# A change to a kernel

A Trainium2 kernel in Tile. Each change is traced through the code before it is run; then its result is given, and at the end why.

## The inputs

From the reference program:

~~~python
kernel_name = 'mk_seq_preln_d4_jaxref_r8_30f0a4'
~~~

The reference program's inputs, by name, type and shape:

~~~text
L0_attn_x: float32 [16, 256, 128]
L0_attn_gamma: float32 [128]
L0_attn_w_q: float32 [128, 1024]
L0_attn_w_kv: float32 [128, 2048]
L0_attn_null_kv: float32 [16, 4, 64]
L0_attn_q_scale: float32 [64]
L0_attn_k_scale: float32 [64]
L0_attn_w_out: float32 [1024, 128]
L0_ffn_w1: float32 [128, 512]
L0_ffn_b1: float32 [512]
L0_ffn_w2: float32 [512, 128]
L0_ffn_b2: float32 [128]
L1_attn_Wc_down: float32 [128, 64]
L1_attn_Wq_up: float32 [64, 128]
L1_attn_Wkv_up: float32 [64, 16]
L1_attn_Wc_proj: float32 [128, 128]
L1_ffn_w1_w: float32 [512, 128]
L1_ffn_w1_s: float32 [512]
L1_ffn_w2_w: float32 [512, 128]
L1_ffn_w2_s: float32 [512]
L1_ffn_h1_w: float32 [512, 512]
L1_ffn_h1_s: float32 [512]
L1_ffn_h2_w: float32 [512, 512]
L1_ffn_h2_s: float32 [512]
L1_ffn_w3_w: float32 [128, 512]
L1_ffn_w3_s: float32 [128]
L2_attn_W_qkv: float32 [128, 3072]
L2_attn_b_qkv: float32 [3072]
L2_attn_W_out: float32 [1024, 128]
L2_attn_b_out: float32 [128]
L2_ffn_gate_w: float32 [8, 128]
L2_ffn_gate_b: float32 [8]
L2_ffn_w1: float32 [8, 512, 128]
L2_ffn_b1: float32 [8, 512]
L2_ffn_w2: float32 [8, 128, 512]
L2_ffn_b2: float32 [8, 128]
L3_attn_w_in: float32 [384, 128]
L3_attn_b_in: float32 [384]
L3_attn_w_out: float32 [128, 128]
L3_attn_b_out: float32 [128]
L3_ffn_W_r: float32 [128, 128]
L3_ffn_W_k: float32 [128, 128]
L3_ffn_W_v: float32 [128, 128]
L3_ffn_mu_r: float32 [128]
L3_ffn_mu_k: float32 [128]
~~~

## The kernel

This version passes the check below. Parts that the changes do not touch are left out, as marked.

~~~python
import math
from contextlib import ExitStack
import concourse.bass as bass
import concourse.tile as tile
from concourse import mybir
# ... lines 6 to 12 stand in the diff
P = 128
B, T, D = 16, 256, 128
NH = 16
NEG = -1.0e30
LN_EPS = 1e-5
# ... lines 18 to 24 stand in the diff
    ("f0b2", 128), ("f1s3", 128), ("a2bo", 128),
    ("gb", 8), ("a3bv", 128), ("a3bo", 128),
]
WA0 = [("qkv", 3072), ("out", 1024), ("w1", 512), ("w2", 512), ("down", 128), ("proj", 128)]
# ... lines 29 to 35 stand in the diff
    for name, n in spec:
        at[name] = (o, o + n)
        o += n
# ... lines 39 to 50 stand in the diff
    pso = ctx.enter_context(tc.tile_pool(name="ps_o", bufs=1, space=PSUM))
    def bank(pool, tag):
        return pool.tile([P, 512], F32, tag=tag, name=tag)
    xg = []
    for g in range(8):
        t = xp.tile([P, 4, D], F32, tag=f"x{g}", name=f"x{g}")
        nc.sync.dma_start(out=t, in_=x_in[2 * g:2 * g + 2].rearrange("b (c p) d -> p (b c) d", p=P))
        xg.append(t)
        if g == 0:
# ... lines 60 to 72 stand in the diff
    nc.scalar.dma_start(out=nk_raw, in_=nullk.rearrange("r (j d) -> r j d", d=64))
    nv_sb = cp.tile([P, 8, 32], F32, tag="nv", name="nv_sb")
    nc.scalar.dma_start(out=nv_sb, in_=nullv.rearrange("r (c n) -> r c n", n=32))
    r_at, nr = _offsets(ROWS)
    row_sb = cp.tile([P, nr], F32, tag="rows", name="row_sb")
    nc.scalar.dma_start(out=row_sb, in_=rows.broadcast_to([P, nr]))
    wl_at, nl = _offsets(WLAT)
    wl = cp.tile([P, nl], F32, tag="wlat", name="wl")
# ... lines 81 to 89 stand in the diff
    def row(name):
        a, z = r_at[name]
        return row_sb[:, a:z]
    def row_over(name, n):
        return row(name).unsqueeze(1).broadcast_to([P, n, r_at[name][1] - r_at[name][0]])
    ident = cp.tile([P, P], F32, tag="ident", name="ident")
    make_identity(nc, ident)
    mhalf = cp.tile([P, 1], F32, tag="mhalf", name="mhalf")
# ... lines 98 to 103 stand in the diff
    for g in range(4):
        for edge, fill in ((0, 1.0), (8, 0.0)):
            nc.gpsimd.affine_select(out=owner, in_=owner, compare_op=ALU.is_ge, fill=fill,
                                    base=32 * g + edge - 1, pattern=[[8, 4]], channel_multiplier=-1)
    def causal(tag, window):
        m = cp.tile([P, 384], F32, tag=tag, name=tag)
        nc.gpsimd.memset(m, 0.0)
        nc.gpsimd.affine_select(out=m[:, 0:128], in_=m[:, 0:128], compare_op=ALU.is_ge, fill=NEG,
                                base=0, pattern=[[-1, 128]], channel_multiplier=1)
        nc.gpsimd.affine_select(out=m[:, 128:384], in_=m[:, 128:384], compare_op=ALU.is_ge, fill=NEG,
                                base=128, pattern=[[-1, 256]], channel_multiplier=1)
        if window:
            nc.gpsimd.affine_select(out=m[:, 128:384], in_=m[:, 128:384], compare_op=ALU.is_ge,
                                    fill=NEG, base=0, pattern=[[1, 256]], channel_multiplier=-1)
        return m
    load_ns = {"act": 0.0, "dve": 0.0}
    def act(out_ap, in_ap, func, n, **kw):
        load_ns["act"] += n / 1.2 + 70 + (93 if "accum_out" in kw else 0)
        return nc.scalar.activation(out_ap, in_ap, func, **kw)
    def dve(n):
        load_ns["dve"] += n * 1.04 + 70
    def evac(out_ap, in_ap, n=512):
        if load_ns["act"] + n / 1.2 <= load_ns["dve"] + n * 1.04:
            load_ns["act"] += n / 1.2 + 60
            nc.scalar.copy(out_ap, in_ap)
        else:
            dve(n)
            nc.vector.tensor_copy(out_ap, in_ap)
    def rsqrt(t, n):
        nc.gpsimd.tensor_tensor(t, t, mhalf[:t.shape[0]].broadcast_to([t.shape[0], n]), ALU.pow)
    def ln_stats(src, nt, times=1):
        tiles = ln_tiles()
        ln_part(src, tiles, 0, nt, times)
        return tiles
    def ln_tiles():
        return (lnp.tile([P, 4, 6], F32, tag="ln_st", name="ln_st", bufs=3),
                lnp.tile([P, 4, 2], F32, tag="ln_mv", name="ln_mv", bufs=3),
                lnp.tile([P, 4], F32, tag="ln_rs", name="ln_rs", bufs=3))
    def ln_part(src, tiles, first, nt, times=1):
        st, mv, rs = tiles
        s = slice(first, first + nt)
        for i in range(first, first + nt):
            nc.vector.bn_stats(st[:, i, :], src[:, i, :])
            nc.vector.bn_aggr(mv[:, i, :], st[:, i, :])
            dve(200)
        if times == 1:
            nc.gpsimd.tensor_scalar(rs[:, s], mv[:, s, 1], LN_EPS, 1.0, ALU.add, ALU.mult)
        else:
            nc.gpsimd.tensor_scalar(rs[:, s], mv[:, s, 1], 1.0 + LN_EPS, LN_EPS * LN_EPS, ALU.mult, ALU.add)
        rsqrt(rs[:, s], nt)
    def ln_apply(src, nt, tiles):
        xn = lnp.tile([P, 4, D], F32, tag="ln_xn", name="ln_xn")
        ln_apply_part(src, xn, tiles, 0, nt)
        return xn
    def ln_apply_part(src, xn, tiles, first, nt):
        _, mv, rs = tiles
        for i in range(first, first + nt):
            nc.vector.tensor_scalar(xn[:, i, :], src[:, i, :], mv[:, i, 0:1], rs[:, i:i + 1],
                                    ALU.subtract, ALU.mult)
            dve(180)
    def layernorm(src, nt, times=1):
        return ln_apply(src, nt, ln_stats(src, nt, times))
    def transposed(xn, nt):
        ps = bank(pst, "t")
        for i in range(nt):
            nc.tensor.transpose(ps[:, i * P:(i + 1) * P], xn[:, i, :], ident)
        return ps
    def mm(o, lhsT, rhs, start=True, stop=True, **kw):
        nc.tensor.matmul(o, lhsT, rhs, start=start, stop=stop, **kw)
# ... lines 173 to 177 left out
    def to_xnT(pool, xn, nt, gamma=None, bufs=None):
        ps = transposed(xn, nt)
        xnT = pool.tile([P, nt * P], F32, tag="xnT", name="xnT", bufs=bufs)
        if gamma is not None:
            act(xnT, ps[:, 0:nt * P], AF.Copy, nt * P, scale=gamma)
        else:
            evac(xnT, ps[:, 0:nt * P], nt * P)
        return xnT
    def run(prep, finish, scores, first, second, late, turn, products, nu, lag=2, beside=None):
        state, units, ends = {}, {}, []
        total = B * nu
        for _ in prep(0, state.setdefault(0, {})):
# ... lines 190 to 229 left out
    def counted(n):
        def mark(f):
            f.steps = n
            return f
        return mark
# ... lines 235 to 247 left out
        return dict(u=u, st=st, s=banks, probs=probs, sums=sums, rs=rs, nm={})
    def wide_late(widths, after=None):
        def late(unit, before, k):
            pair, un = (0, unit) if k == 3 else (1, before) if k == 1 else (0, None)
            if un is None:
                return
            c = slice(pair * 4, pair * 4 + 4)
            nc.vector.reciprocal(un["rs"][:, c], un["sums"][:, c])
            dve(4)
            for j in range(2):
                pr = un["probs"][:, 2 * pair + j, :]
                for qc, (a, z) in enumerate(widths):
                    i = (2 * pair + j) * 2 + qc
                    nc.gpsimd.tensor_scalar(pr[:, a:z], pr[:, a:z], un["rs"][:, i:i + 1], 1.0, ALU.mult, ALU.mult)
            if pair == 1 and after is not None:
                after(un)
        return late
# ... lines 265 to 271 left out
    def wide_products(pool, un, blocks, bufs):
        u, tiles, pT = un["u"], un["st"], un["pT"]
        if u == 0:
            tiles["OT"] = pool.tile([P, 8, 256], F32, tag="OT", name="OT", bufs=bufs)
        V, OT = tiles["V"], tiles["OT"]
        o_ps = bank(pso, "o")
        for pair in range(2):
            for k, (kc, q0, at) in enumerate(blocks):
                for j in range(2):
                    hj = 2 * pair + j
                    h = 4 * u + hj
                    mm(o_ps[j * 64:j * 64 + 64, pair * 256 + q0:pair * 256 + 256], V[:, kc, h * 64:(h + 1) * 64],
                       pT[:, hj, at:at + 256 - q0], k == 0 and pair == 0, k == len(blocks) - 1,
                       skip_group_check=True)
        evac(OT[:, 2 * u:2 * u + 2, :], o_ps.rearrange("p (c q) -> p c q", c=2))
    def wide_out(b, tiles, w_out, more=None):
        y = bank(pst, "t")
        OT = tiles["OT"]
        for qc in range(2):
            for c in range(8):
                mm(y[:, qc * P:(qc + 1) * P], OT[:, c, qc * P:(qc + 1) * P], w_out[:, c * D:(c + 1) * D],
                   c == 0, c == 7 and more is None)
            if more is not None:
                more(y, qc)
        tok_major_add(b, y)
# ... lines 297 to 311 left out
        return dict(u=u, st=st, s=s, probs=probs, nm={})
# ... lines 313 to 326 left out
    def narrow_turn(pool, un, k):
        if k == 0:
            un["pT"] = pool.tile([P, 4, 512], F32, tag="pT", name="pT", bufs=1)
        t = bank(pst, "t")
        for g in range(4):
            nc.tensor.transpose(t[:, g * P:(g + 1) * P], un["probs"][:, g, k * P:(k + 1) * P], ident)
        evac(un["pT"][:, k, :], t)
    def narrow_products(pool, un):
        u, st, pT = un["u"], un["st"], un["pT"]
# ... lines 336 to 373 left out
    def narrow_out3(b, st, w_out):
        y = bank(pst, "t")
        for qc in range(2):
            mm(y[:, qc * P:(qc + 1) * P], st["yT"][:, qc * P:(qc + 1) * P], w_out)
        tok_major_add(b, y)
    with tc.tile_pool(name="a0c", bufs=1) as ac, tc.tile_pool(name="a0", bufs=2) as ap:
# ... lines 380 to 382 left out
        nc.gpsimd.iota(dist, pattern=[[1, 258]], base=-130, channel_multiplier=-1,
                       allow_small_or_imprecise_dtypes=True)
        nc.gpsimd.affine_select(out=dist, in_=dist, compare_op=ALU.is_ge, fill=NEG, base=130,
                                pattern=[[-1, 258]], channel_multiplier=1)
        bias = ac.tile([P, NH, 258], F32, tag="bias", name="bias")
# ... lines 388 to 447 left out
            def values(k):
                i, c = divmod(k, 2)
                ps = bank(pst, "t")
                mm(ps, xnT[:, i * P:(i + 1) * P], wqkv[:, 2048 + c * 512:2048 + (c + 1) * 512])
                evac(V[:, i, c * 512:(c + 1) * 512], ps)
            def turned(n, c):
                i, which = divmod(n, 2)
                t = bank(pst, "t")
                for k in range(4):
                    nc.tensor.transpose(t[:, k * P:(k + 1) * P], raws[n][:, (4 * c + k) * P:(4 * c + k + 1) * P], ident)
                t3 = t.rearrange("p (c q) -> p c q", c=4)
                if which == 0:
                    evac(QT[:, 4 * c:4 * c + 4, i * P:(i + 1) * P], t3)
                else:
                    act(KT[:, 4 * c:4 * c + 4, 2 + i * P:2 + (i + 1) * P], t3, AF.Copy, 540, scale=kqs)
# ... lines 463 to 498 left out
                nc.gpsimd.tensor_copy(un["st"]["pn"][:, qc, 4 * un["u"]:4 * un["u"] + 4, :], un["probs"][:, :, a:a + 2])
# ... lines 500 to 514 left out
    with tc.tile_pool(name="f0", bufs=2) as fp:
        o1, o2 = w0_at["w1"][0], w0_at["w2"][0]
        for g in range(8):
# ... lines 518 to 520 left out
            hT = fp.tile([P, 4, 512], F32, tag="hT", name="hT")
# ... lines 522 to 531 left out
    with tc.tile_pool(name="a1c", bufs=1) as ac, tc.tile_pool(name="a1", bufs=2) as ap, \
            tc.tile_pool(name="f1", bufs=1) as fp:
# ... lines 534 to 543 left out
        def prep(b, st):
            stats = ln_stats(x_of(b), 2)
            yield
            xn = ln_apply(x_of(b), 2, stats)
            yield
            xnT = to_xnT(ap, xn, 2)
# ... lines 550 to 573 left out
        at = {k: a for k, (a, _) in w1_at.items()}
# ... lines 575 to 579 left out
        def feed_forward(g, beside, base):
            x, kept = xg[g], {}
            def put(i, f):
                beside.setdefault(base + i, []).append(f)
            def stats(i):
                if i == 0:
                    kept["ln"] = ln_tiles()
                ln_part(x, kept["ln"], i, 2)
            def apply(i):
                if i == 0:
                    kept["xn"] = lnp.tile([P, 4, D], F32, tag="ln_xn", name="ln_xn")
                ln_apply_part(x, kept["xn"], kept["ln"], i, 2)
            def turned():
                kept["xnT"] = to_xnT(fp, kept["xn"], 4)
            def gated(c):
                if c == 0:
                    kept["h"] = fp.tile([P, 4, 512], F32, tag="hT", name="hT")
                xnT = kept["xnT"]
# ... lines 598 to 603 left out
                nc.vector.scalar_tensor_tensor(th, th, 1.0, pa, ALU.add, ALU.mult)
                nc.vector.scalar_tensor_tensor(kept["h"][:, c, :], pb, s12[:, c:c + 1], th, ALU.mult, ALU.mult)
                dve(512)
                dve(512)
            def hidden(name, src, u):
                if u == 0:
                    kept[name] = fp.tile([P, 4, 512], F32, tag=name, name=name)
                o, half = divmod(u, 2)
                if half == 0:
                    kept["ps"] = bank(pss, "s")
                ps = kept["ps"]
                for c in (2 * half, 2 * half + 1):
                    a = at[name] + c * 512 + o * P
                    mm(ps, w1[:, a:a + P], kept[src][:, c, :], c == 0, c == 3)
                if half == 1:
                    evac(kept[name][:, o, :], ps)
            def gelus(name, s):
                for o in range(4):
                    act(kept[name][:, o, :], kept[name][:, o, :], AF.Gelu, 512, scale=vec(s, o))
                load_ns["act"] += 2600
            def down(i):
                if i == 0:
                    kept["y"] = bank(pss, "s")
                for c in range(4):
                    a = at["w3"] + c * D
                    mm(kept["y"][:, i * P:(i + 1) * P], kept["h2"][:, c, i * P:(i + 1) * P], w1[:, a:a + D],
                       c == 0, c == 3)
                if i == 3:
                    ys = fp.tile([P, 4, D], F32, tag="ys", name="ys", bufs=2)
                    nc.vector.tensor_tensor(ys, kept["y"].rearrange("p (c d) -> p c d", d=D), row_over("f1s3", 4),
                                            ALU.mult)
                    dve(512)
                    nc.gpsimd.tensor_tensor(x, x, ys, ALU.add)
            put(0, lambda: stats(0))
            put(1, lambda: stats(2))
            put(4, lambda: apply(0))
            put(5, lambda: apply(2))
            put(6, turned)
            for c in range(4):
                put(9 + c, lambda c=c: gated(c))
            for u in range(8):
                put(14 + u, lambda u=u: hidden("h1", "h", u))
                put(25 + u, lambda u=u: hidden("h2", "h1", u))
            put(22.5, lambda: gelus("h1", "f1h1"))
            put(33.5, lambda: gelus("h2", "f1h2"))
            for i in range(4):
                put(36 + i // 2, lambda i=i: down(i))
        beside = {}
        for g in range(8):
            feed_forward(g, beside, 24 * g + 35)
        run(prep, (lambda b, st: narrow_out1(ap, b, st), lambda b, st: narrow_out2(ap, b, st),
                   lambda b, st: narrow_out3(b, st, wproj)),
            lambda b, u, st: narrow_scores(ap, u, st), lambda un, k: narrow_first(ap, un, k, mask1),
# ... lines 657 to 663 stand in the diff
        wqkv = w2[:, w2_at["qkv"][0]:w2_at["qkv"][1]]
        wout2 = w2[:, w2_at["out"][0]:w2_at["out"][1]]
        parts2 = ((0, 256), (256, 512))
        @counted(15)
        def prep(b, st):
            stats = ln_stats(x_of(b), 2)
            yield
# ... lines 671 to 677 stand in the diff
            st.update(QT=QT, KT=KT, V=V)
            yield
            for c in range(8):
                ps = bank(pst, "t")
                mm(ps[:, 0:256], wqkv[:, c * P:(c + 1) * P], xnT)
                mm(ps[:, 256:512], wqkv[:, 1024 + c * P:1024 + (c + 1) * P], xnT)
                nc.vector.tensor_scalar(QT[:, c, :], ps[:, 0:256], vec("a2bq", c), 0.125, ALU.add, ALU.mult)
                dve(320)
                act(KT[:, c, :], ps[:, 256:512], AF.Identity, 256, bias=vec("a2bk", c))
                yield
            for i in range(2):
                for c in range(2):
                    ps = bank(pst, "t")
                    mm(ps, xnT[:, i * P:(i + 1) * P], wqkv[:, 2048 + c * 512:2048 + (c + 1) * 512])
                    nc.vector.tensor_tensor(V[:, i, c * 512:(c + 1) * 512], ps,
                                            bv[:, c * 512:(c + 1) * 512], ALU.add)
                    dve(512)
                    yield
        def scores(b, u, st):
            return wide_scores(ap, u, parts2, st)
        def first(un, k):
            for h in ((0, 1), (2,), (3,), ())[k]:
                nm = un["nm"][h] = ap.tile([P, 2], F32, tag="nm", name="nm", bufs=8)
                nc.vector.tensor_reduce(nm, un["s"][h].rearrange("p (q k) -> p q k", q=2), AX.X, ALU.max, negate=True)
                dve(512)
        def second(un, k):
            for h in ((0, 1), (2,), (3,), ())[k]:
                for qc, (a, z) in enumerate(parts2):
                    i = 2 * h + qc
                    act(un["probs"][:, h, a:z], un["s"][h][:, a:z], AF.Exp, 330, bias=un["nm"][h][:, qc:qc + 1],
                        accum_out=un["sums"][:, i:i + 1])
# ... lines 709 to 769 stand in the diff
            nc.gpsimd.memset(t, 0.0)
            for hh in range(4):
                c = 24 + (hh if hh < 3 else 0)
                nc.gpsimd.memset(t[:, :, :, hh, c:c + 1], 1.0)
            VP.append(t)
        @counted(5)
        def prep(b, st):
            stats = ln_stats(x_of(b), 2)
            yield
            xn = ln_apply(x_of(b), 2, stats)
            nc.gpsimd.tensor_tensor(x_of(b), x_of(b), row_over("a3bo", 2), ALU.add)
            yield
            xnT = to_xnT(ap, xn, 2)
            yield
# ... lines 784 to 791 stand in the diff
            st.update(QT=QT, KM=narrow_keys(ap, KT))
            yield
# ... lines 794 to 800 stand in the diff
            vp = VP[b % 2]
            V4 = V.rearrange("p c (g h d) -> p c g h d", g=4, h=4)
            for hh in range(4):
                a = 8 * (hh % 3)
# ... lines 805 to 848 stand in the diff
        return v.reshape(-1, P).T
    def chunks(w):
        return w.reshape(-1, P, w.shape[1]).transpose(1, 0, 2).reshape(P, -1)
    def side(*ws):
        return np.ascontiguousarray(np.concatenate(ws, axis=1))
    bqkv, bin3 = i["L2_attn_b_qkv"], i["L3_attn_b_in"]
    vecs = side(
        i["L0_attn_gamma"][:, None],
# ... lines 857 to 863 stand in the diff
    rows = np.concatenate([
        i["L0_ffn_b2"], i["L1_ffn_w3_s"], i["L2_attn_b_out"],
        i["L2_ffn_gate_b"], bin3[256:], i["L3_attn_b_out"],
    ])[None, :]
    null = i["L0_attn_null_kv"].reshape(16, 2, 2, 64)
    nullk = np.ascontiguousarray(null[:, :, 0].reshape(8, 2, 2, 64).transpose(0, 2, 1, 3).reshape(16, 128))
    nullv = np.zeros((2, 64, 8, 8, 2, 2), null.dtype)
    for c in range(8):
        for j in range(2):
            nullv[j, :, c, c, j, :] = null[2 * c + j, :, 1].T
    wkv1 = i["L1_attn_Wkv_up"]
    wv1 = np.zeros((64, 4, 32), wkv1.dtype)
# ... lines 876 to 883 stand in the diff
        "vecs": vecs, "rows": np.ascontiguousarray(rows),
        "bv2": np.ascontiguousarray(bqkv[None, 2048:]), "nullk": nullk, "nullv": nullv.reshape(P, 256),
        "wa0": side(i["L0_attn_w_q"], i["L0_attn_w_kv"], chunks(i["L0_attn_w_out"]),
                    i["L0_ffn_w1"], chunks(i["L0_ffn_w2"]), side(i["L1_attn_Wc_down"], np.zeros((P, 64), wkv1.dtype)), i["L1_attn_Wc_proj"]),
        "wlat": np.concatenate([side(i["L1_attn_Wq_up"], np.tile(wkv1[:, :8], (1, 16)), wv1.reshape(64, 128)),
                                np.zeros((64, 384), wkv1.dtype)]),
# ... lines 890 to 898 stand in the diff
    import numpy as _np
    import concourse.bacc as _bacc
    import concourse.tile as _tile
# ... lines 902 to 905 left out
    for name, a in _pack({k: _np.asarray(v) for k, v in inputs.items()}).items():
        arrays[f"in_{name}_dram"] = a
        args.append(nc.dram_tensor(f"in_{name}_dram", a.shape, _mybir.dt.from_np(a.dtype), kind="ExternalInput").ap())
    args.append(nc.dram_tensor("out_0_dram", (B, T, D), F32, kind="ExternalOutput").ap())
# ... lines 910 to 913 left out
~~~

## The check

Each version is built for the chip and then run in the instruction-level simulator with its race detector on. The run must end, and the outputs must be finite and agree with the reference within bounds. A version can fail by a data race, a semaphore race, a deadlock, NaN or inf, wrong values, a read of memory that it has not written, or a refusal by the build. The simulator fills memory that was never written with NaN and refuses most reads of bytes that still belong to an earlier tile. Tile gives a tile its slot at its first write; tiles of one tag take their slots in the order in which the code first writes them, while other ready work may be reordered; a deadlock over slots is found when the kernel is built.

## Change 1, to the kernel above

~~~diff
--- before.py
+++ after.py
@@ -6,7 +6,7 @@
 from concourse.masks import make_identity
 from concourse._compat import with_exitstack
 F32 = mybir.dt.float32
-U32 = mybir.dt.uint32
+I32 = mybir.dt.int32
 AF = mybir.ActivationFunctionType
 ALU = mybir.AluOpType
 AX = mybir.AxisListType
@@ -18,7 +18,7 @@
 VECS = [
     ("gamma", 1), ("qs", 1), ("ks", 1), ("f0b1", 4),
     ("f1s1", 4), ("f1s2", 4), ("f1h1", 4), ("f1h2", 4),
-    ("a2bq", 8), ("a2bk", 8), ("f2b1", 32),
+    ("a2bq", 8), ("a2bk", 8),
     ("a3bq", 1), ("a3bk", 1), ("mur", 1), ("muk", 1),
 ]
 ROWS = [
@@ -29,7 +29,10 @@
 WLAT = [("q", 128), ("k", 128), ("v", 128)]
 WB1 = [("w1", 512), ("w2", 512), ("h1", 2048), ("h2", 2048), ("w3", 512)]
 WA2 = [("qkv", 3072), ("out", 1024)]
-WB2 = [("w1", 4096), ("w2", 4096)]
+WEX = [("w1", 512), ("w2", 512), ("b1", 4), ("b2", 128)]
+EX_PARTS = ((0, 4), (4, 8))
+EX_BLOCKS = [4 * (z - a) + 7 for a, z in EX_PARTS]
+EX_MOST = max(EX_BLOCKS)
 WA3 = [("q", 128), ("k", 128), ("v", 128), ("out", 128), ("r", 128), ("fk", 128), ("fv", 128)]
 def _offsets(spec):
     at, o = {}, 0
@@ -39,12 +42,13 @@
     return at, o
 @with_exitstack
 def preln_d4_kernel(ctx: ExitStack, tc: tile.TileContext, x_in, vecs, rows, bv2, nullk, nullv,
-                    wa0, wlat, wb1, wa2, wb2, gatew, moeb2, wa3, out):
+                    wa0, wlat, wb1, wa2, wex, gatew, wa3, out):
     nc = tc.nc
     PSUM = bass.MemoryType.PSUM
     cp = ctx.enter_context(tc.tile_pool(name="const", bufs=1))
     xp = ctx.enter_context(tc.tile_pool(name="x", bufs=1))
     wp = ctx.enter_context(tc.tile_pool(name="weights", bufs=1))
+    dp = ctx.enter_context(tc.tile_pool(name="rows", bufs=1, space=bass.MemoryType.DRAM))
     lnp = ctx.enter_context(tc.tile_pool(name="ln", bufs=2))
     pss = ctx.enter_context(tc.tile_pool(name="ps_s", bufs=4, space=PSUM))
     pst = ctx.enter_context(tc.tile_pool(name="ps_t", bufs=3, space=PSUM))
@@ -60,13 +64,12 @@
             v_at, nv = _offsets(VECS)
             vec_sb = cp.tile([P, nv], F32, tag="vecs", name="vec_sb")
             nc.scalar.dma_start(out=vec_sb, in_=vecs)
-    def load(spec, src, tag, parts=P, by=1):
+    def load(spec, src, tag, pool=wp):
         at, n = _offsets(spec)
-        t = wp.tile([parts, n], F32, tag=tag, name=f"w_{tag}")
+        t = pool.tile([P, n], F32, tag=tag, name=f"w_{tag}")
         for a, z in at.values():
-            step = max(1024, (z - a) // by)
-            for s in range(a, z, step):
-                nc.sync.dma_start(out=t[:, s:min(z, s + step)], in_=src[:, s:min(z, s + step)])
+            for s in range(a, z, 1024):
+                nc.sync.dma_start(out=t[:, s:min(z, s + 1024)], in_=src[:, s:min(z, s + 1024)])
         return t, at
     w0, w0_at = load(WA0, wa0, "wA")
     nk_raw = cp.tile([16, 2, 64], F32, tag="nk_raw", name="nk_raw")
@@ -81,9 +84,9 @@
     nc.scalar.dma_start(out=wl, in_=wlat)
     gw_sb = cp.tile([P, 8], F32, tag="gw", name="gw_sb")
     nc.scalar.dma_start(out=gw_sb, in_=gatew)
-    mb2_sb = cp.tile([8, D], F32, tag="mb2", name="mb2_sb")
-    nc.scalar.dma_start(out=mb2_sb, in_=moeb2)
-    w1, w1_at = load(WB1, wb1, "wB")
+    w1_pool = ExitStack()
+    w1, w1_at = load(WB1, wb1, "wB", w1_pool.enter_context(tc.tile_pool(name="weights1", bufs=1)))
+    w3, w3_at = load(WA3, wa3, "wC")
     def vec(name, i=0):
         a = v_at[name][0] + i
         return vec_sb[:, a:a + 1]
@@ -98,6 +101,26 @@
     nc.gpsimd.memset(mhalf, -0.5)
     iota8 = cp.tile([P, 8], F32, tag="iota8", name="iota8")
     nc.gpsimd.iota(iota8, pattern=[[1, 8]], base=0, channel_multiplier=0,
+                   allow_small_or_imprecise_dtypes=True)
+    ex_rows, ex_y = [], []
+    zero = cp.tile([P, D], F32, tag="zero", name="zero")
+    nc.gpsimd.memset(zero, 0.0)
+    for part, n in enumerate(EX_BLOCKS):
+        ex_rows.append(dp.tile([n * P, D], F32, tag=f"rows{part}", name=f"ex_rows{part}"))
+        ex_y.append(dp.tile([n * P, D], F32, tag=f"y{part}", name=f"ex_y{part}"))
+        nc.sync.dma_start(out=ex_rows[part].rearrange("(j p) d -> p j d", p=P),
+                          in_=zero.unsqueeze(1).broadcast_to([P, n, D]))
+    ones = cp.tile([P, P], F32, tag="ones", name="ones")
+    nc.gpsimd.memset(ones, 1.0)
+    before = cp.tile([P, P], F32, tag="before", name="before")
+    nc.gpsimd.affine_select(out=before, in_=ones, compare_op=ALU.is_ge, fill=0.0, base=-1,
+                            pattern=[[1, P]], channel_multiplier=-1)
+    before8 = cp.tile([P, 8, 8], F32, tag="before8", name="before8")
+    nc.gpsimd.affine_select(out=before8, in_=ones[:, 0:64].rearrange("p (a b) -> p a b", b=8),
+                            compare_op=ALU.is_ge, fill=0.0, base=-1, pattern=[[1, 8], [-1, 8]],
+                            channel_multiplier=0)
+    iota128 = cp.tile([P, EX_MOST], F32, tag="iota128", name="iota128")
+    nc.gpsimd.iota(iota128, pattern=[[P, EX_MOST]], base=0, channel_multiplier=0,
                    allow_small_or_imprecise_dtypes=True)
     owner = cp.tile([P, 4], F32, tag="owner", name="owner")
     nc.gpsimd.memset(owner, 0.0)
@@ -657,7 +680,166 @@
             narrow_second, None, lambda un, k: narrow_turn(ap, un, k), lambda un: narrow_products(ap, un), 3,
             beside=beside)
     w2, w2_at = load(WA2, wa2, "wA")
-    w3, w3_at = load(WB2, wb2, "wB")
+    w1_pool.close()
+    xq = ctx.enter_context(tc.tile_pool(name="ex", bufs=2))
+    class Experts:
+        def __init__(self, part):
+            self.lo, self.hi = EX_PARTS[part]
+            self.nt, self.nblk = 4 * (self.hi - self.lo), EX_BLOCKS[part]
+            self.rows, self.y = ex_rows[part], ex_y[part]
+            self.xn, self.blk = {}, {}
+        def tiles(self):
+            nt = self.nt
+            self.oh = xq.tile([P, nt, 8], F32, tag="oh", name="oh", bufs=1)
+            self.ct = xq.tile([P, 2, nt, 8], F32, tag="ct", name="ct", bufs=1)
+            self.sofar = xq.tile([P, nt + 1, 8], F32, tag="sofar", name="sofar", bufs=1)
+            nc.gpsimd.memset(self.sofar[:, 0, :], 0.0)
+        def stats(self, g, i):
+            if i == 0:
+                self.ln = ln_tiles()
+            ln_part(xg[g], self.ln, i, 2)
+        def apply(self, g, i):
+            if i == 0:
+                self.xn[g] = xq.tile([P, 4, D], F32, tag="xn", name="xn", bufs=5)
+            ln_apply_part(xg[g], self.xn[g], self.ln, i, 2)
+        def turned(self, g):
+            self.xnT = to_xnT(xq, self.xn[g], 4, bufs=1)
+        def chosen(self, g):
+            ps = bank(pst, "t")
+            for i in range(4):
+                mm(ps[:, i * 8:(i + 1) * 8], self.xnT[:, i * P:(i + 1) * P], gw_sb)
+            lg = xq.tile([P, 4, 8], F32, tag="lg", name="lg", bufs=1)
+            nc.vector.tensor_tensor(lg, ps[:, 0:32].rearrange("p (c e) -> p c e", e=8), row_over("gb", 4), ALU.add)
+            mx = xq.tile([P, 2, 4], F32, tag="mx", name="mx", bufs=1)
+            nc.vector.tensor_reduce(mx[:, 0, :], lg, AX.X, ALU.max)
+            nc.vector.tensor_tensor(lg, lg, mx[:, 0, :].unsqueeze(2).broadcast_to([P, 4, 8]), ALU.is_equal)
+            nc.vector.scalar_tensor_tensor(lg, lg, -64.0, iota8.unsqueeze(1).broadcast_to([P, 4, 8]), ALU.mult, ALU.add)
+            nc.vector.tensor_reduce(mx[:, 1, :], lg, AX.X, ALU.min)
+            a = 4 * (g - self.lo)
+            nc.vector.tensor_tensor(self.oh[:, a:a + 4, :], lg, mx[:, 1, :].unsqueeze(2).broadcast_to([P, 4, 8]),
+                                    ALU.is_equal)
+            dve(500)
+        def counted(self, g):
+            a = 4 * (g - self.lo)
+            oh = self.oh[:, a:a + 4, :].rearrange("p c e -> p (c e)")
+            ps = bank(pst, "t")
+            mm(ps[:, 0:32], before, oh)
+            mm(ps[:, 32:64], ones, oh)
+            nc.vector.tensor_copy(self.ct[:, :, a:a + 4, :], ps[:, 0:64].rearrange("p (k c e) -> p k c e", k=2, c=4))
+            dve(64)
+            for t in range(a, a + 4):
+                nc.gpsimd.tensor_tensor(self.sofar[:, t + 1, :], self.sofar[:, t, :], self.ct[:, 1, t, :], ALU.add)
+        def gate(self, g, put, at):
+            if g == self.lo:
+                put(at, self.tiles)
+            put(at, lambda: self.stats(g, 0))
+            put(at + 1, lambda: self.stats(g, 2))
+            put(at + 4, lambda: self.apply(g, 0))
+            put(at + 5, lambda: self.apply(g, 2))
+            put(at + 6, lambda: self.turned(g))
+            put(at + 8, lambda: self.chosen(g))
+            put(at + 10, lambda: self.counted(g))
+        def blocks_of(self):
+            nt, nblk = self.nt, self.nblk
+            big = xq.tile([P, EX_MOST * 8], F32, tag="big", name="big", bufs=1)
+            c = big[:, 0:8 * nt].rearrange("p (e k) -> p e k", e=8)
+            nc.vector.tensor_tensor(c, self.sofar[:, nt, :].unsqueeze(2).broadcast_to([P, 8, nt]),
+                                    iota128[:, 0:nt].unsqueeze(1).broadcast_to([P, 8, nt]), ALU.is_gt)
+            nb = xq.tile([P, 3, 8], F32, tag="nb", name="nb", bufs=1)
+            nc.vector.tensor_reduce(nb[:, 0, :], c, AX.X, ALU.add)
+            c = big[:, 0:64].rearrange("p (e k) -> p e k", e=8)
+            nc.vector.tensor_tensor(c, before8, nb[:, 0, :].unsqueeze(1).broadcast_to([P, 8, 8]), ALU.mult)
+            nc.vector.tensor_reduce(nb[:, 1, :], c, AX.X, ALU.add)
+            nc.vector.tensor_tensor(nb[:, 2, :], nb[:, 0, :], nb[:, 1, :], ALU.add)
+            nc.vector.tensor_scalar(nb[:, 1:3, :], nb[:, 1:3, :], float(P), None, ALU.mult)
+            dve(500)
+            self.nb, self.big = nb, big
+        def places(self):
+            nt = self.nt
+            pos = xq.tile([P, nt], F32, tag="pos", name="pos", bufs=1)
+            cum = self.ct[:, 0, :, :]
+            nc.vector.tensor_tensor(cum, cum, self.sofar[:, 0:nt, :], ALU.add)
+            nc.vector.tensor_tensor(cum, cum, self.nb[:, 1, :].unsqueeze(1).broadcast_to([P, nt, 8]), ALU.add)
+            nc.vector.tensor_tensor(cum, cum, self.oh, ALU.mult)
+            nc.vector.tensor_reduce(pos, cum, AX.X, ALU.add)
+            self.idx = xq.tile([P, nt], I32, tag="idx", name="idx")
+            nc.vector.tensor_copy(self.idx, pos)
+            dve(700)
+        def owners(self):
+            nblk = self.nblk
+            c = self.big[:, 0:8 * nblk].rearrange("p (j e) -> p j e", e=8)
+            nc.vector.tensor_tensor(c, iota128[:, 0:nblk].unsqueeze(2).broadcast_to([P, nblk, 8]),
+                                    self.nb[:, 2, :].unsqueeze(1).broadcast_to([P, nblk, 8]), ALU.is_ge)
+            own = xq.tile([P, nblk], F32, tag="own", name="own", bufs=1)
+            nc.vector.tensor_reduce(own, c, AX.X, ALU.add)
+            nc.vector.tensor_scalar(own, own, 7.0, None, ALU.min)
+            self.own = xq.tile([P, nblk], I32, tag="owni", name="owni")
+            nc.vector.tensor_copy(self.own, own)
+            dve(500)
+        def route(self, put, at):
+            put(at, self.blocks_of)
+            put(at + 1, self.places)
+            put(at + 2, self.owners)
+        def scatter(self, t):
+            nc.gpsimd.indirect_dma_start(out=self.rows, out_offset=bass.IndirectOffsetOnAxis(ap=self.idx[:, t:t + 1], axis=0),
+                                         in_=self.xn[self.lo + t // 4][:, t % 4, :], in_offset=None)
+        def fetch(self, j):
+            e = nc.values_load(self.own[0:1, j:j + 1], engines=[mybir.EngineType.SP], min_val=0, max_val=7)
+            w = xq.tile([P, ex_n], F32, tag="w", name="w", bufs=3)
+            nc.sync.dma_start(out=w, in_=wex[bass.ds(e, 1)].rearrange("o p n -> p (o n)"))
+            xs = xq.tile([P, D], F32, tag="xs", name="xs", bufs=3)
+            nc.sync.dma_start(out=xs, in_=self.rows[j * P:(j + 1) * P, :])
+            self.blk[j] = dict(w=w, xs=xs)
+        def block_turn(self, j):
+            k = self.blk[j]
+            ps = bank(pst, "t")
+            nc.tensor.transpose(ps[:, 0:P], k["xs"], ident)
+            k["xsT"] = xq.tile([P, P], F32, tag="xsT", name="xsT")
+            evac(k["xsT"], ps[:, 0:P], P)
+        def block_up(self, j):
+            k = self.blk[j]
+            a, b = ex_at["w1"][0], ex_at["b1"][0]
+            ps = bank(pss, "s")
+            for c in range(4):
+                mm(ps[:, c * P:(c + 1) * P], k["w"][:, a + c * P:a + (c + 1) * P], k["xsT"])
+            k["hT"] = h = xq.tile([P, 4, P], F32, tag="hT", name="hT")
+            for c in range(4):
+                bb = k["w"][:, b + c:b + c + 1]
+                if c % 2:
+                    nc.vector.tensor_scalar(h[:, c, :], ps[:, c * P:(c + 1) * P], bb, 0.0, ALU.add, ALU.max)
+                else:
+                    nc.scalar.activation(h[:, c, :], ps[:, c * P:(c + 1) * P], AF.Relu, bias=bb)
+        def block_down(self, j):
+            k = self.blk.pop(j)
+            a, b = ex_at["w2"][0], ex_at["b2"][0]
+            ps = bank(pst, "t")
+            for c in range(4):
+                mm(ps[:, 0:D], k["hT"][:, c, :], k["w"][:, a + c * D:a + (c + 1) * D], c == 0, c == 3)
+            ys = xq.tile([P, D], F32, tag="ys", name="ys")
+            nc.vector.tensor_tensor(ys, ps[:, 0:D], k["w"][:, b:b + D], ALU.add)
+            dve(128)
+            nc.sync.dma_start(out=self.y[j * P:(j + 1) * P, :], in_=ys)
+        def blocks(self, put, at, every):
+            when = [int(at + every * j) for j in range(self.nblk)]
+            for j, i in enumerate(when):
+                put(when[j - 3] + 2 if j > 2 else at - 4, lambda j=j: self.fetch(j))
+                put(i, lambda j=j: self.block_turn(j))
+                put(i + 1, lambda j=j: self.block_up(j))
+                put(i + 2, lambda j=j: self.block_down(j))
+        def gather(self, t):
+            self.yg = self.__dict__.get("yg", {})
+            self.yg[t] = y = xq.tile([P, D], F32, tag="yg", name="yg", bufs=4)
+            nc.gpsimd.indirect_dma_start(out=y, out_offset=None, in_=self.y,
+                                         in_offset=bass.IndirectOffsetOnAxis(ap=self.idx[:, t:t + 1], axis=0))
+        def added(self, t):
+            x = xg[self.lo + t // 4][:, t % 4, :]
+            nc.gpsimd.tensor_tensor(x, x, self.yg.pop(t), ALU.add)
+        def back(self, put, at, every):
+            for t in range(self.nt):
+                put(int(at + every * t), lambda t=t: self.gather(t))
+                put(int(at + every * (t + 2)), lambda t=t: self.added(t))
+    ex_at, ex_n = _offsets(WEX)
+    ex = [Experts(part) for part in range(2)]
     with tc.tile_pool(name="a2c", bufs=1) as ac, tc.tile_pool(name="a2", bufs=2) as ap:
         bv = ac.tile([P, 1024], F32, tag="bv", name="bv")
         nc.scalar.dma_start(out=bv, in_=bv2.broadcast_to([P, 1024]))
@@ -671,7 +853,7 @@
             xn = ln_apply(x_of(b), 2, stats)
             nc.gpsimd.tensor_tensor(x_of(b), x_of(b), row_over("a2bo", 2), ALU.add)
             yield
-            xnT = to_xnT(ap, xn, 2)
+            xnT = to_xnT(ap, xn, 2, bufs=1)
             QT = ap.tile([P, 8, 256], F32, tag="QT", name="QT")
             KT = ap.tile([P, 8, 256], F32, tag="KT", name="KT")
             V = ap.tile([P, 2, 1024], F32, tag="V", name="V")
@@ -709,61 +891,23 @@
         def turn(un, k):
             wide_turn(ap, un, k, (0, 256, 128, 384))
         def products(un):
-            wide_products(ap, un, ((0, 0, 0), (1, 0, 256)), 2)
-        run(prep, (lambda b, st: wide_out(b, st, wout2),), scores, first, second, wide_late(parts2), turn, products, 4)
-    w4, w4_at = load(WA3, wa3, "wA")
-    with tc.tile_pool(name="f2", bufs=2) as fp:
-        e1, e2 = w3_at["w1"][0], w3_at["w2"][0]
-        for g in range(8):
-            x = xg[g]
-            xnT = to_xnT(fp, layernorm(x, 4), 4)
-            lg_ps = bank(pso, "o")
-            for i in range(4):
-                mm(lg_ps[:, i * 8:(i + 1) * 8], xnT[:, i * P:(i + 1) * P], gw_sb)
-            lg = fp.tile([P, 4, 8], F32, tag="lg", name="lg")
-            nc.vector.tensor_tensor(lg, lg_ps[:, 0:32].rearrange("p (c e) -> p c e", e=8),
-                                    row_over("gb", 4), ALU.add)
-            oh = fp.tile([P, 4, 8], F32, tag="oh", name="oh")
-            for i in range(4):
-                m8 = fp.tile([P, 8], F32, tag="m8", name="m8")
-                i8 = fp.tile([P, 8], U32, tag="i8", name="i8")
-                f8 = fp.tile([P, 1], F32, tag="f8", name="f8")
-                nc.vector.max(m8, lg[:, i, :])
-                nc.vector.max_index(i8, m8, lg[:, i, :])
-                nc.vector.tensor_copy(f8, i8[:, 0:1])
-                nc.vector.tensor_scalar(oh[:, i, :], iota8, f8, None, ALU.is_equal)
-            oh_ps = bank(pso, "o")
-            for i in range(4):
-                nc.tensor.transpose(oh_ps[0:8, i * P:(i + 1) * P], oh[:, i, :], ident)
-            ohT = fp.tile([8, 512], F32, tag="ohT", name="ohT")
-            evac(ohT, oh_ps[0:8, :])
-            y = bank(pst, "t")
-            for i in range(4):
-                mm(y[:, i * P:(i + 1) * P], ohT[:, i * P:(i + 1) * P], mb2_sb)
-            nc.vector.tensor_tensor(x, y.rearrange("p (c d) -> p c d", d=D), x, ALU.add)
-            for e in range(8):
-                hT = fp.tile([P, 4, 512], F32, tag="hT", name="hT")
-                for c in range(4):
-                    ps = bank(pss, "s")
-                    a = e1 + (e * 4 + c) * P
-                    mm(ps, w3[:, a:a + P], xnT)
-                    bb = vec("f2b1", e * 4 + c)
-                    if c == 3:
-                        nc.vector.tensor_scalar(hT[:, c, :], ps, bb, 0.0, ALU.add, ALU.max)
-                    else:
-                        nc.scalar.activation(hT[:, c, :], ps, AF.Relu, bias=bb)
-                y = bank(pst, "t")
-                for i in range(4):
-                    for c in range(4):
-                        a = e2 + (e * 4 + c) * D
-                        mm(y[:, i * P:(i + 1) * P], hT[:, c, i * P:(i + 1) * P], w3[:, a:a + D],
-                           c == 0, c == 3)
-                for i in range(4):
-                    nc.vector.scalar_tensor_tensor(x[:, i, :], y[:, i * P:(i + 1) * P], oh[:, i, e:e + 1],
-                                                   x[:, i, :], ALU.mult, ALU.add)
-    with tc.tile_pool(name="a3c", bufs=1) as ac, tc.tile_pool(name="a3", bufs=2) as ap:
+            wide_products(ap, un, ((0, 0, 0), (1, 0, 256)), 1)
+        beside = {}
+        def put(i, f):
+            beside.setdefault(i, []).append(f)
+        for g in range(7):
+            ex[g // 4].gate(g, put, 32 * g + 41)
+        ex[0].route(put, 153)
+        for t in range(16):
+            put(156 + t, lambda t=t: ex[0].scatter(t))
+        ex[0].blocks(put, 178, 2)
+        ex[0].back(put, 232, 1)
+        run(prep, (lambda b, st: wide_out(b, st, wout2),), scores, first, second, wide_late(parts2), turn, products, 4,
+            beside=beside)
+    with tc.tile_pool(name="a3c", bufs=1) as ac, tc.tile_pool(name="a3", bufs=2) as ap, \
+            tc.tile_pool(name="f3", bufs=2) as fp:
         mask3 = causal("mask3", True)
-        at = {k: a for k, (a, _) in w4_at.items()}
+        at = {k: a for k, (a, _) in w3_at.items()}
         VP = []
         for k in range(2):
             t = ac.tile([P, 2, 4, 4, 32], F32, tag=f"VP{k}", name=f"VP{k}")
@@ -784,8 +928,8 @@
             QT = ap.tile([P, 256], F32, tag="QT", name="QT")
             KT = ap.tile([P, 256], F32, tag="KT", name="KT")
             ps = bank(pst, "t")
-            mm(ps[:, 0:256], w4[:, at["q"]:at["q"] + P], xnT)
-            mm(ps[:, 256:512], w4[:, at["k"]:at["k"] + P], xnT)
+            mm(ps[:, 0:256], w3[:, at["q"]:at["q"] + P], xnT)
+            mm(ps[:, 256:512], w3[:, at["k"]:at["k"] + P], xnT)
             nc.vector.tensor_scalar(QT, ps[:, 0:256], vec("a3bq"), 1.0 / math.sqrt(8.0), ALU.add, ALU.mult)
             act(KT, ps[:, 256:512], AF.Identity, 256, bias=vec("a3bk"))
             dve(320)
@@ -794,7 +938,7 @@
             V = ap.tile([P, 2, D], F32, tag="V", name="V")
             ps = bank(pst, "t")
             for i in range(2):
-                mm(ps[:, i * P:(i + 1) * P], xnT[:, i * P:(i + 1) * P], w4[:, at["v"]:at["v"] + D])
+                mm(ps[:, i * P:(i + 1) * P], xnT[:, i * P:(i + 1) * P], w3[:, at["v"]:at["v"] + D])
             nc.vector.tensor_tensor(V, ps[:, 0:256].rearrange("p (c d) -> p c d", d=D),
                                     row_over("a3bv", 2), ALU.add)
             dve(256)
@@ -805,44 +949,88 @@
                 nc.gpsimd.tensor_copy(vp[:, :, :, hh, a:a + 8], V4[:, :, :, hh, :])
             st["V"] = lambda kc, g, hh: vp[:, kc, g, hh, :]
             yield
+        def mix(g, put, base):
+            x, kept = xg[g], {}
+            def stats(i):
+                if i == 0:
+                    kept["ln"] = ln_tiles()
+                ln_part(x, kept["ln"], i, 2)
+            def apply(i):
+                if i == 0:
+                    kept["xn"] = lnp.tile([P, 4, D], F32, tag="ln_xn", name="ln_xn")
+                ln_apply_part(x, kept["xn"], kept["ln"], i, 2)
+            def turned():
+                ps = transposed(kept["xn"], 4)
+                kept["xs"] = xs = fp.tile([P, 2, 257], F32, tag="xs", name="xs")
+                nc.gpsimd.memset(xs[:, :, 0:1], 0.0)
+                evac(xs[:, :, 1:257], ps.rearrange("p (b t) -> p b t", b=2))
+            def mixed():
+                xs = kept["xs"]
+                prev = xs[:, :, 0:256]
+                df = fp.tile([P, 2, 256], F32, tag="df", name="df")
+                nc.gpsimd.tensor_tensor(df, xs[:, :, 1:257], prev, ALU.subtract)
+                kept["df"] = df
+            def mixed2():
+                prev, df = kept["xs"][:, :, 0:256], kept["df"]
+                xr = fp.tile([P, 2, 256], F32, tag="xr", name="xr")
+                xk = fp.tile([P, 2, 256], F32, tag="xk", name="xk")
+                nc.vector.scalar_tensor_tensor(xk, df, vec("muk"), prev, ALU.mult, ALU.add)
+                nc.vector.scalar_tensor_tensor(xr, df, vec("mur"), prev, ALU.mult, ALU.add)
+                dve(512)
+                dve(512)
+                kept.update(xr=xr, xk=xk)
+            def keys():
+                k_ps = bank(pss, "s")
+                mm(k_ps, w3[:, at["fk"]:at["fk"] + D], kept["xk"].rearrange("p b t -> p (b t)"))
+                kr = fp.tile([P, 512], F32, tag="kr", name="kr")
+                act(kr, k_ps, AF.Relu, 512, scale=0.5)
+                kept["ka"] = ka = fp.tile([P, 512], F32, tag="ka", name="ka")
+                nc.vector.tensor_tensor(ka, kr, k_ps, ALU.mult)
+                dve(512)
+            def gates():
+                r_ps = bank(pss, "s")
+                xr2 = kept["xr"].rearrange("p b t -> p (b t)")
+                for i in range(4):
+                    mm(r_ps[:, i * P:(i + 1) * P], xr2[:, i * P:(i + 1) * P], w3[:, at["r"]:at["r"] + D])
+                kept["rg"] = rg = fp.tile([P, 512], F32, tag="rg", name="rg")
+                act(rg, r_ps, AF.Tanh, 512, scale=0.5)
+            def values():
+                v_ps = bank(pss, "s")
+                ka = kept["ka"]
+                for i in range(4):
+                    mm(v_ps[:, i * P:(i + 1) * P], ka[:, i * P:(i + 1) * P], w3[:, at["fv"]:at["fv"] + D])
+                rv = fp.tile([P, 4, D], F32, tag="rv", name="rv")
+                nc.vector.scalar_tensor_tensor(rv.rearrange("p c d -> p (c d)"), kept["rg"], 1.0, v_ps, ALU.add, ALU.mult)
+                dve(512)
+                ot = fp.tile([P, 4, D], F32, tag="ot", name="ot")
+                nc.gpsimd.tensor_tensor(ot, x, rv, ALU.add)
+                nc.sync.dma_start(out=out[2 * g:2 * g + 2].rearrange("b (c p) d -> p (b c) d", p=P), in_=ot)
+            put(base, lambda: stats(0))
+            put(base + 1, lambda: stats(2))
+            put(base + 4, lambda: apply(0))
+            put(base + 5, lambda: apply(2))
+            put(base + 6, turned)
+            put(base + 8, mixed)
+            put(base + 10, mixed2)
+            put(base + 12, keys)
+            put(base + 13, gates)
+            put(base + 15, values)
+        beside = {}
+        def put(i, f):
+            beside.setdefault(i, []).append(f)
+        ex[1].gate(7, put, 0)
+        ex[1].route(put, 12)
+        for t in range(16):
+            put(15 + t, lambda t=t: ex[1].scatter(t))
+        ex[1].blocks(put, 36, 1.5)
+        ex[1].back(put, 74, 1)
+        for g in range(8):
+            mix(g, put, 24 * g + 36)
         run(prep, (lambda b, st: narrow_out1(ap, b, st), lambda b, st: narrow_out2(ap, b, st),
-                   lambda b, st: narrow_out3(b, st, w4[:, at["out"]:at["out"] + D])),
+                   lambda b, st: narrow_out3(b, st, w3[:, at["out"]:at["out"] + D])),
             lambda b, u, st: narrow_scores(ap, u, st), lambda un, k: narrow_first(ap, un, k, mask3),
-            narrow_second, None, lambda un, k: narrow_turn(ap, un, k), lambda un: narrow_products(ap, un), 3)
-    with tc.tile_pool(name="f3", bufs=2) as fp:
-        for g in range(8):
-            x = xg[g]
-            ps = transposed(layernorm(x, 4), 4)
-            xs = fp.tile([P, 2, 257], F32, tag="xs", name="xs")
-            nc.gpsimd.memset(xs[:, :, 0:1], 0.0)
-            evac(xs[:, :, 1:257], ps.rearrange("p (b t) -> p b t", b=2))
-            prev = xs[:, :, 0:256]
-            df = fp.tile([P, 2, 256], F32, tag="df", name="df")
-            nc.vector.tensor_tensor(df, xs[:, :, 1:257], prev, ALU.subtract)
-            xr = fp.tile([P, 2, 256], F32, tag="xr", name="xr")
-            xk = fp.tile([P, 2, 256], F32, tag="xk", name="xk")
-            nc.vector.scalar_tensor_tensor(xk, df, vec("muk"), prev, ALU.mult, ALU.add)
-            nc.vector.scalar_tensor_tensor(xr, df, vec("mur"), prev, ALU.mult, ALU.add)
-            k_ps = bank(pss, "s")
-            mm(k_ps, w4[:, at["fk"]:at["fk"] + D], xk.rearrange("p b t -> p (b t)"))
-            kr = fp.tile([P, 512], F32, tag="kr", name="kr")
-            nc.scalar.activation(kr, k_ps, AF.Relu)
-            ka = fp.tile([P, 512], F32, tag="ka", name="ka")
-            nc.gpsimd.tensor_tensor(ka, kr, kr, ALU.mult)
-            r_ps = bank(pss, "s")
-            xr2 = xr.rearrange("p b t -> p (b t)")
-            for i in range(4):
-                mm(r_ps[:, i * P:(i + 1) * P], xr2[:, i * P:(i + 1) * P], w4[:, at["r"]:at["r"] + D])
-            rg = fp.tile([P, 512], F32, tag="rg", name="rg")
-            nc.scalar.activation(rg, r_ps, AF.Sigmoid)
-            v_ps = bank(pst, "t")
-            for i in range(4):
-                mm(v_ps[:, i * P:(i + 1) * P], ka[:, i * P:(i + 1) * P], w4[:, at["fv"]:at["fv"] + D])
-            rv = fp.tile([P, 4, D], F32, tag="rv", name="rv")
-            nc.vector.tensor_tensor(rv.rearrange("p c d -> p (c d)"), v_ps, rg, ALU.mult)
-            ot = fp.tile([P, 4, D], F32, tag="ot", name="ot")
-            nc.gpsimd.tensor_tensor(ot, x, rv, ALU.add)
-            nc.sync.dma_start(out=out[2 * g:2 * g + 2].rearrange("b (c p) d -> p (b c) d", p=P), in_=ot)
+            narrow_second, None, lambda un, k: narrow_turn(ap, un, k), lambda un: narrow_products(ap, un), 3,
+            beside=beside)
 def _pack(i):
     import numpy as np
     def cols(v):
@@ -857,7 +1045,7 @@
         np.tile(i["L0_attn_q_scale"], 2)[:, None], np.tile(i["L0_attn_k_scale"], 2)[:, None],
         cols(i["L0_ffn_b1"]),
         cols(i["L1_ffn_w1_s"]), cols(i["L1_ffn_w2_s"]), cols(i["L1_ffn_h1_s"]), cols(i["L1_ffn_h2_s"]),
-        cols(bqkv[:1024]), cols(bqkv[1024:2048]), cols(i["L2_ffn_b1"].reshape(-1)),
+        cols(bqkv[:1024]), cols(bqkv[1024:2048]),
         cols(bin3[:128]), cols(bin3[128:256]),
         i["L3_ffn_mu_r"][:, None], i["L3_ffn_mu_k"][:, None],
     )
@@ -876,8 +1064,12 @@
     for j in range(4):
         a = 8 * (j % 3)
         wv1[:, j, a:a + 8] = wkv1[:, 8:]
-    e1 = i["L2_ffn_w1"].transpose(2, 0, 1).reshape(P, 4096)
-    e2 = i["L2_ffn_w2"].transpose(0, 2, 1).reshape(8, 4, P, D).transpose(2, 0, 1, 3).reshape(P, 4096)
+    wex = np.concatenate([
+        i["L2_ffn_w1"].transpose(0, 2, 1),
+        i["L2_ffn_w2"].transpose(0, 2, 1).reshape(8, 4, P, D).transpose(0, 2, 1, 3).reshape(8, P, 512),
+        i["L2_ffn_b1"].reshape(8, 4, P).transpose(0, 2, 1),
+        np.broadcast_to(i["L2_ffn_b2"][:, None, :], (8, P, D)),
+    ], axis=2)
     win3 = i["L3_attn_w_in"].T
     return {
         "x": np.ascontiguousarray(i["L0_attn_x"]),
@@ -890,9 +1082,8 @@
         "wb1": side(i["L1_ffn_w1_w"].T, i["L1_ffn_w2_w"].T, chunks(i["L1_ffn_h1_w"].T),
                     chunks(i["L1_ffn_h2_w"].T), chunks(i["L1_ffn_w3_w"].T)),
         "wa2": side(i["L2_attn_W_qkv"], chunks(i["L2_attn_W_out"])),
-        "wb2": side(e1, e2),
+        "wex": np.ascontiguousarray(wex),
         "gatew": np.ascontiguousarray(i["L2_ffn_gate_w"].T),
-        "moeb2": np.ascontiguousarray(i["L2_ffn_b2"]),
         "wa3": side(win3, i["L3_attn_w_out"].T, i["L3_ffn_W_r"].T, i["L3_ffn_W_k"].T, i["L3_ffn_W_v"].T),
     }
 def kernel(**inputs):
~~~

### Trace

1. The hunks, in order.
- `U32` becomes `I32`, and `f2b1` leaves `VECS`.
- `WEX` has 512+512+4+128 = 1156 columns. `EX_BLOCKS` = [23, 23].
- The signature gains `wex` and loses `wb2` and `moeb2`. A DRAM pool `rows` is added.
- `load` takes a pool. `wB` moves to the closable pool `weights1`, and `wa3` loads early under tag `wC`.
- New constants are `zero`, `ones`, `before`, `before8` and `iota128`. `ex_rows` is zero-filled; `ex_y` is not.
- `Experts` uses SBUF pool `ex`, PSUM tags `t` and `s`, indirect DMAs and `values_load`.
- In a2, `xnT` and `OT` drop to one buffer, and the dense `f2` loop is removed.
- `w4` becomes `w3`. `f3` becomes `mix`, run beside a3.
- `_pack` builds `wex`.

2. Arguments and packing. The dict order `wa2, wex, gatew, wa3` matches the signature. The old `transpose(2, 0, 1)` gave [d, e, f] and the new `transpose(0, 2, 1)` gives [e, d, f], the same lhsT per expert. `w2` becomes [e, p, c, d], read at `a + c * D`. Column c of `b1` for expert e equals the old column `e * 4 + c`. `b2` is repeated on every partition.

3. Is `oh` one-hot under ties? `is_equal` marks the maxima. `lg * -64 + iota8` gives e − 64 at a maximum and e elsewhere, so the minimum is the lowest maximal index, and exactly one entry equals it.

4. Counts. `before` keeps 1 where −1 − p + q ≥ 0, so `mm(ps[:, 0:32], before, oh)` counts tokens p < q, and `ones` gives the totals. Both are single matmuls with start set, on disjoint columns. The Trainium skill, "PSUM — Partial Sum Buffer", states that the first-matmul flag clears bits and not data, so columns 0:32 survive. `sofar[:, 0]` is memset in `tiles`, which is put ahead of `stats` at the same step. `sofar[:, t + 1]` is then filled for t = 0..15 on the same partitions. All 16 columns of `oh` and `ct` are written before `route`: g = 3 counts at 137 + 10 = 147 < 153, and g = 7 counts at 10 < 12.

5. Can a row index leave the 2944 rows? `c` compares each count with 0, 128, …, 1920, so the sum is ceil(n/128). Eight ceilings over 2048 tokens total at most 16 + 7 = 23. `before8` keeps b < a, an exclusive prefix. With counts 300 and 200, the blocks are 3 and 2, the starts 0 and 384, and the ends 384 and 640. `own` is 0 for j = 0..2, since 128j < 384, and 1 for j = 3, 4. Spare blocks clamp to 7. Positions are unique and below 2944, which meets the rule in the Trainium skill, "DMA: Bandwidth & Descriptors", that scatter indices must not repeat within one DMA. `big` has 184 columns and uses 128, 64 and 184.

6. Unwritten DRAM? `fetch` reads all 23 blocks of `rows`, and the zero DMA writes every one beforehand. `block_down` writes all 23 blocks of `y`, the last at 222 + 2 = 224 in part 0 and 69 + 2 = 71 in part 1. Gathers begin at 232 and 74. Scatters end at 171 and 30, and the first fetches are at 174 and 32. The same skill page warns that one queue does not order two DMAs. The order here comes from both buffers being `dp.tile` tiles, whose dependencies Tile tracks.

7. Slots in `ex`.
- `xn` has 5 buffers. g0..g3 are held until the scatters at 156–171, g4 takes the fifth at 173, and g5 at 205, g6 at 237 and g7 in a3 take freed ones.
- `oh`, `ct` and `sofar` have one buffer each. Part 0 last reads them at 154, and part 1 first writes them from 169.
- `idx` and `owni` have two buffers for two parts.
- `w` and `xs` have 3. With `every` = 1.5, `when` = 36, 37, 39, 40, …, 69. `fetch(3)` lands at 38 behind `block_down(0)`, which was appended earlier, and `fetch(22)` at 66 behind `block_down(19)`.
- `xsT` and `hT` are read one step after their write, with at most two live.
- `yg` has 4 buffers and at most three live.
No cycle forms among these tags.

8. Order of updates to `x`. a2 has 64 units. At four steps each, batch 2g+1 ends at 32g + 31, and a lag of two units gives 32g + 39, below the gate at 32g + 41. The passing a1 offset, 24g + 35 against 24g + 31 with three finish stages, agrees with that count. `mix` at 24g + 36 is one step later still. In a3, `added(t)` runs at 76 + t, so batch 8 (t = 0, 1) is complete at 77. Its units start at 96, and a prep one batch ahead starts at 84. Batch 15 is complete at 91. `mix(7)` ends at 219, beyond 192 steps, but a1 already puts work at 240. The body of `run` is left out, so these step numbers are inferred.

9. PSUM sharing. `block_up` takes tag `s` while the wide scores may hold all four banks. Their readers, `first` and `second`, take no data from the experts; which stands first on an engine is in the left-out `run`. One-buffer `OT` requires `wide_out(b)` to free it before the evacuation in the next batch's products. A cycle through `pT` and `o` would need `wide_out` written two units late, and the deciding lines are left out. One-buffer `xnT` is read only inside its own prep. ScalarE and VectorE alternate on one bank in `block_up`, and Tile serialises same-bank pairs.

10. Operands. GpSimd touches only SBUF in `sofar`, `df`, `added` and `ot`. Each VectorE instruction has at most one PSUM tensor input: `lg`, `ys`, `ka`, `rv`. The indirect DMAs issue from GpSimd, and none casts. On `values_load` and its register use across 46 calls, the Trainium skill does not say; `self.own` is written by `tensor_copy` at 155 and 14, before any load.

11. `mix` arithmetic. `kr * k_ps` = 0.5·relu(k)², so `v_ps` is half the old value. `tanh(r/2) + 1` = 2·sigmoid(r). The product equals the old `rv`. `w3` sits under its own tag, so the removed wait on `wA` is not needed.

12. Space per partition. `ex` comes to about 39 KiB: `xn` 10, `w` 13.6, `hT` 4, `xnT` 2, `yg` 2, and small tags. In a2, 32 KiB of `wB`, 8 of `OT` and 1 of `xnT` go, while 3.5 of `wC` and about 2 of constants arrive. Net growth is between 2 and 3 KiB. The total cannot be formed without the `probs` and `pT` sizes. In a3, `f3` adds 36 KiB beside the narrow tiles. `weights1` closes after the a1 pools and before `ex` opens.

13. Weighing. No printed line yields a certain fault. The possible ones are a build refusal over space or registers, a slot cycle through `OT` or tag `s`, and a race on the dynamic accesses. The riskiest new access is `fetch` reading `self.rows[j * P:(j + 1) * P, :]` and `self.own`. It is closed by the zero-fill DMA on `ex_rows[part]` and by `at - 4` falling after the last scatter. The forecast is a pass.

Verdict before the run: it passes the check (chance of passing: 57 in 100).

### Result

The version passed the check. It also gave the right result on a Trainium2 chip.

## Why change 1 passed

A near version deadlocked:

~~~text
DeadlockException: Deadlock detected!
Tile w_19044 (needed by I-19045, InstDMACopy from kernel.py::789) is waiting for a slot of tag 'w' (without tag= or offset=, a tile's tag is its name) of pool 'ex' (bufs=2); all of that tag's slots are held by w_18895, w_18909.
Tile s_19115 (needed by I-19116, InstMatmult from kernel.py::195) is waiting for a slot of tag 's' (without tag= or offset=, a tile's tag is its name) of pool 'ps_s' (bufs=4); all of that tag's slots are held by s_19087, s_19088, s_19093, s_19094.
If the tiles on a line above must be live at the same time, raise bufs= for their tag or give some of them another tag.
  line 1100, in kernel: with _tile.TileContext(nc) as tc:
~~~

From that version to this one:

~~~diff
--- before.py
+++ after.py
@@ -786,7 +786,7 @@
         def fetch(self, j):
             e = nc.values_load(self.own[0:1, j:j + 1], engines=[mybir.EngineType.SP], min_val=0, max_val=7)
-            w = xq.tile([P, ex_n], F32, tag="w", name="w")
+            w = xq.tile([P, ex_n], F32, tag="w", name="w", bufs=3)
             nc.sync.dma_start(out=w, in_=wex[bass.ds(e, 1)].rearrange("o p n -> p (o n)"))
-            xs = xq.tile([P, D], F32, tag="xs", name="xs")
+            xs = xq.tile([P, D], F32, tag="xs", name="xs", bufs=3)
             nc.sync.dma_start(out=xs, in_=self.rows[j * P:(j + 1) * P, :])
             self.blk[j] = dict(w=w, xs=xs)
@@ -821,9 +821,10 @@
             nc.sync.dma_start(out=self.y[j * P:(j + 1) * P, :], in_=ys)
         def blocks(self, put, at, every):
-            for j in range(self.nblk):
-                put(int(at + every * (j - 2 if j > 1 else -2)), lambda j=j: self.fetch(j))
-                put(int(at + every * j), lambda j=j: self.block_turn(j))
-                put(int(at + every * (j + 1)), lambda j=j: self.block_up(j))
-                put(int(at + every * (j + 2)), lambda j=j: self.block_down(j))
+            when = [int(at + every * j) for j in range(self.nblk)]
+            for j, i in enumerate(when):
+                put(when[j - 3] + 2 if j > 2 else at - 4, lambda j=j: self.fetch(j))
+                put(i, lambda j=j: self.block_turn(j))
+                put(i + 1, lambda j=j: self.block_up(j))
+                put(i + 2, lambda j=j: self.block_down(j))
         def gather(self, t):
             self.yg = self.__dict__.get("yg", {})
~~~

The first tag that the message names is `w`, in `Experts.fetch`. A weight tile is live from its DMA until `block_down` reads `w2` and `b2`. The rule comes from the check as stated: a tile takes its slot at its first write, tiles of one tag are first written in code order, and a cycle over slots is found at build.

`at - 4` fetches blocks 0, 1 and 2 before any block runs, which `bufs=3` covers. `put(when[j - 3] + 2 ...)` places every later fetch in the step of `block_down(j - 3)`, appended behind it. At most three tiles are live, and the freeing instruction is always written first.

The near version had two slots. With `every` = 2, `fetch(2)` stood at step 178, while `block_down(0)` stood at 182 and `block_down(1)` at 184. The message shows `w_19044` waiting on `w_18895` and `w_18909`, likely blocks 0 and 1; it does not name them.

The second line, tag `s` of `ps_s` with all four slots held, is likely where the cycle lies: `block_up(0)` stood at step 180, the first of its unit, where `second` has yet to read the four banks. The passing version still has `bank(pss, "s")` in `block_up`; it is likely safe there because in a2 `i + 1` puts it at the odd steps 179, 181, …, where `second` has already been written for some of its unit's banks. Which of the two hunks alone suffices: not run.

The trace in hindsight. The forecast was right. Step 7 counted three slots for `w` and `xs`, `fetch(3)` at 38 behind `block_down(0)`, `fetch(22)` at 66 behind `block_down(19)`; both steps recount correctly, but what decided it is the step of `block_up` against the four banks of `s`, which step 7 does not treat.

Step 13 ranked the DRAM read in `fetch` as riskiest; the near run puts the risk in the slots of `s`, with `w` likely waiting behind them. Steps 8 and 9 rested on the left-out `run`, and step 9 did not test `s` against the order of `block_up` and `second`. Step 12 formed no total, and step 10 left `values_load` open. The result settles space, registers, the cycles through `OT` and `s`, and the race on the dynamic accesses for this version; the chip run gave the right values.

To carry over. When a change prefetches tiles of one tag ahead of a staged pipeline, count the tiles live from each first write to the last read against `bufs`. Check that the instruction freeing a slot is written before the fetch that needs it.
